# A change to a kernel

A Trainium2 kernel in raw Bass. Each change is traced through the code before it is run; then its result is given, and at the end why.

## The inputs

From the reference program:

~~~python
kernel_name = 'mk_perceiver_d2_seqx_r8_b15bf7'
~~~

The reference program's inputs, by name, type and shape:

~~~text
x: float32 [1, 64, 128]
ctx_1024: float32 [1, 6272, 128]
L0_xattn_Wq: float32 [128, 128]
L0_xattn_bq: float32 [128]
L0_xattn_Wk: float32 [128, 128]
L0_xattn_bk: float32 [128]
L0_xattn_Wv: float32 [128, 128]
L0_xattn_bv: float32 [128]
L0_xattn_Wo: float32 [128, 128]
L0_xattn_bo: float32 [128]
L0_attn_Wq: float32 [16, 64, 128]
L0_attn_bq: float32 [16, 64]
L0_attn_Wk: float32 [16, 64, 128]
L0_attn_bk: float32 [16, 64]
L0_attn_Wv: float32 [16, 64, 128]
L0_attn_bv: float32 [16, 64]
L0_attn_proj: float32 [1024, 128]
L0_ffn_router_w: float32 [128, 8]
L0_ffn_w1: float32 [8, 128, 128]
L0_ffn_w2: float32 [8, 128, 128]
L0_ffn_shared_gate_up: float32 [128, 256]
L0_ffn_shared_down: float32 [128, 128]
L0_ffn_shared_gate_w: float32 [128, 1]
L1_xattn_Wq: float32 [128, 128]
L1_xattn_bq: float32 [128]
L1_xattn_Wk: float32 [128, 128]
L1_xattn_bk: float32 [128]
L1_xattn_Wv: float32 [128, 128]
L1_xattn_bv: float32 [128]
L1_xattn_Wp: float32 [128, 128]
L1_xattn_bp: float32 [128]
L1_xattn_q_gamma: float32 [8]
L1_xattn_q_beta: float32 [8]
L1_xattn_k_gamma: float32 [8]
L1_xattn_k_beta: float32 [8]
L1_attn_qkv_w: float32 [384, 128]
L1_attn_qkv_b: float32 [384]
L1_attn_proj_w: float32 [128, 128]
L1_attn_proj_b: float32 [128]
L1_ffn_gate_w: float32 [128, 32]
L1_ffn_shared_gate_w: float32 [128, 256]
L1_ffn_shared_up_w: float32 [128, 256]
L1_ffn_shared_down_w: float32 [256, 128]
L1_ffn_routed_gate_w: float32 [32, 128, 256]
L1_ffn_routed_up_w: float32 [32, 128, 256]
L1_ffn_routed_down_w: float32 [32, 256, 128]
~~~

## The kernel

This version passes the check below. Parts that the changes do not touch are left out, as marked.

~~~python
from contextlib import ExitStack
import numpy as np
import concourse.bass as bass
from concourse import mybir
F32 = mybir.dt.float32
F32R = mybir.dt.float32r
U32 = mybir.dt.uint32
ALU = mybir.AluOpType
ACT = mybir.ActivationFunctionType
AX = mybir.AxisListType.X
AX2 = mybir.AxisListType.XY
P = 128
T = 64
D = 128
S = 6272
H = 16
DH = D // H
NG = 4
HG = H // NG
GC = HG * DH
GQ = HG * T
NT = S // P
BT = 4
NB = -(-NT // BT)
CW = BT * P
AUG = DH + 1
SH = 16
SD = 64
NP_ = SH // 2
E0, E1 = 8, 32
F0, F1 = 128, 256
EW = 3 * F1
EPS = 1e-5
XSCALE = DH ** -0.5
QROWS = P
XR = 3 * GC
HR = 64
HC = GC // 2
LO_Q, SHIFT, LO_K = HC, 2 * HC, 3 * HC
KC = [(0, 2), (2, 4), (4, 7), (7, 10), (10, NB)]
CTX_PIECES = [0, 512, 1536, 3072, 4608, S]
MAXN = 2 * NB
KEYS_AHEAD = 6
STEPS_OF_GROUP = [[0]] + [[b, b + 1] for b in range(1, NB, 2)]
MAX_BANKS = (4, 5, 7)
PROBS = 3
def slot_list():
    out = [("max", 1, 0), ("max", 1, 1), ("shift", 0, 0)]
    for g in range(1, NG):
        out += [("max", g, m) for m in range(2, MAXN)]
        if g + 1 < NG:
            out += [("max", g + 1, 0), ("max", g + 1, 1)]
        out += [("shift", g, 0)]
    return out
SLOTS = slot_list()
EARLY_SLOTS = 3
def slots_of_steps():
    out, at, blocks = [], EARLY_SLOTS, 0
    for g in range(NG):
        for step in STEPS_OF_GROUP:
            blocks += len(step)
            ahead = EARLY_SLOTS + 1 + -(-27 * blocks // NB)
            upto = min(len(SLOTS) - (blocks < (NG - 1) * NB), ahead)
            kind, _, m = SLOTS[upto - 1]
            upto -= kind == "max" and m % 2 == 0
            out.append(list(range(at, upto)))
            at = upto
    assert at == len(SLOTS)
    return out
STEP_SLOTS = slots_of_steps()
READS_OF_LAYER = NB + len(SLOTS)
def slots_before(l):
    return l * READS_OF_LAYER + NB
STEPS = 2 * (NB + 1)
DONE = {"out": 4, "ln1": 6, "qk": 10, "v": 14, "probs": 16, "z": 16, "ln2": 18, "ffn": 24, "h": STEPS, "ln3": STEPS}
ACT_DONE = {"ln1": 4, "v": 10, "exp": 10, "ln2": 16, "ffn": 18, "ln3": STEPS}
HI_DONE = {"scores": 3, "z": 5, "h": 9, "y": 11}
def v_schedule(c):
    done = [0, 0, 1, 1, 2, 2] + [2 + min(6, -(-2 * n // 3)) + max(0, 3 * (n - 8) // 4) for n in range(NB)] + [NB]
    at = c + KEYS_AHEAD
    return range(done[at - 1] if at else 0, done[at] if c + 1 < NB else NB)
def v_bank(l, c):
    return 2 + c % 2 if l == 0 else c % 4
def width(c):
    return min(CW, S - c * CW)
def tiles(i):
    return min(BT, NT - i * BT)
HE_CHUNKS = [(0, 2), (2, 8), (8, 16), (16, 24), (24, E1)]
FIRST = [("wk0", P, D), ("bk0", P, 1)]
EARLY = [("wv0", P, D), ("wq0x3", P, NG * XR), ("bq0x3", XR, NG), ("wo0", P, D)]
LATE = [("wqa", P, SH * SD), ("wka", P, SH * SD), ("wva", P, SH * SD), ("proja", P, NP_ * D),
        ("bqa", P, NP_), ("bka", P, NP_), ("bva", P, SH),
        ("w1", P, (E0 + 2) * F0), ("w2", P, E0 * D), ("sdown0", P, D), ("router0", P, E0 + 1)]
CONST = [("ident", P, P), ("avg", P, P), ("sel", P, 2 * AUG), ("fold", P, T),
         ("headmask", P, H), ("causal", P, T), ("iota", P, E1), ("cos", T, DH), ("sin", T, DH),
         ("qgb", QROWS, 2), ("kgb", P, 2), ("x", T, D)]
ROWS = [("bv0", T, D), ("bo0", T, D), ("bv1", T, D), ("bp1", T, D), ("bproj1", T, D), ("bqkv1", T, 3 * D)]
SMALL1 = [("wv1", P, D), ("wp1", P, D), ("wproj1", P, D), ("gate1", P, E1)]
RAW1 = [("wk1", P, D), ("wq1", P, D), ("cen", P, P), ("cen3", P, NG * XR), ("bk1", P, 1), ("bq1x3", XR, NG)]
TAIL1 = [("wqkv1", P, 3 * D), ("sgu1", P, 2 * F1), ("sdown1", P, 2 * D)]
PACKS = {"first": FIRST, "early": EARLY, "late": LATE, "const": CONST, "rows": ROWS, "small1": SMALL1, "raw1": RAW1, "tail1": TAIL1}
def words(pack):
    return sum(w for _, _, w in PACKS[pack])
NEAR = (3 * S - words("tail1")) // EW
assert (E1 - NEAR) * EW <= words("first") + words("early") + words("late")
def perceiver(nc, ctxT, packs, experts, out):
    with ExitStack() as ctx:
        def sb(name, shape, dt=F32):
            return ctx.enter_context(nc.sbuf_tensor(name, shape, dt))
        def sem(name):
            return ctx.enter_context(nc.semaphore(name))
        ps = ctx.enter_context(nc.psum_tensor("ps", [P, 8, 512], F32))
        arena = sb("arena", [P, 3 * S])
        ctx_sb, khi, klo = arena[:, 0:S], arena[:, S:2 * S], arena[:, 2 * S:3 * S]
        kst = sb("kst", [P, 2, S], F32R)
        qst = sb("qst", [P, NG, P], F32R)
        vaug = sb("vaug", [P, NT, H, AUG])
        prob = sb("prob", [P, PROBS, 2, BT * P])
        w0 = sb("w0", [P, words("first") + words("early") + words("late")])
        consts = sb("consts", [P, words("const")])
        rows = sb("rows", [T, words("rows")])
        small1 = sb("small1", [P, words("small1")])
        hmask = sb("hmask", [P, HG // 2])
        lowrow = sb("lowrow", [P, 1])
        wk1c = sb("wk1c", [P, D])
        rowsof = sb("rowsof", [P, P])
        bk1c = sb("bk1c", [P, 1])
        bk1g = sb("bk1g", [P, 1])
        bq1c = sb("bq1c", [P, NG])
        y = sb("y", [T, D])
        yT2 = sb("yT2", [P, 2 * T])
        attT = sb("attT", [P, T])
        avsb = sb("avsb", [P, GQ])
        eps_col = sb("eps_col", [P, 1])
        mx = sb("mx", [P, 2, NB])
        mneg = sb("mneg", [P, 2])
        mhl = sb("mhl", [P, 2, 2])
        st6 = sb("st6", [T, 6])
        mv = sb("mv", [T, 2])
        lnv = sb("lnv", [T, 1])
        rstd = sb("rstd", [T, 1])
        stat = sb("stat", [P, 4 * 16])
        idx8 = sb("idx8", [P, 8], U32)
        view = {}
        late_at = words("first") + words("early")
        base = {"first": (w0, 0), "early": (w0, words("first")), "late": (w0, late_at), "const": (consts, 0), "rows": (rows, 0),
                "small1": (small1, 0), "raw1": (w0, late_at),
                "tail1": (arena, NEAR * EW)}
# ... lines 149 to 157 left out
        scratch = flat[:, 2048:3072]
        wq0s, wq1s = flat[:, 0:NG * P], w0[:, 0:NG * P]
        q_a, q_b = scratch[:, 0:256], scratch[:, 256:512]
        sa_q, sa_k, sa_s = flat[:, 0:1024], flat[:, 1024:1536], flat[:, 1536:2048]
# ... lines 162 to 164 left out
        SL = (E0 + 2) // 2
        f0_sig, f0_h, f0_hT = (flat[:, k * SL * F0:(k + 1) * SL * F0] for k in range(3))
        vflat = vaug.rearrange("p t h a -> p (t h a)")
        f1_mask, f1_x, f1_h1 = (vflat[:, k * E1 * T:(k + 1) * E1 * T].rearrange("p (e q) -> p e q", e=E1) for k in range(3))
        f1_he = (f1_x, f1_h1)
        f1_u, f1_sig, f1_h = (flat[0:T, k * 2 * F1:(k + 1) * 2 * F1].rearrange("p (w f) -> p w f", w=2) for k in range(3))
        f1_hT, y2, f1_row = flat[:, 1536:1792], flat[:, 1792:1920], flat[:, 1920:1984]
        def expert(e):
            return arena[:, e * EW:(e + 1) * EW] if e < NEAR else w0[:, (e - NEAR) * EW:(e - NEAR + 1) * EW]
        in_pack = {n: sem("in_" + n) for n in PACKS}
        in_ctx = [sem(f"in_ctx{i}") for i in range(len(CTX_PIECES) - 1)]
        in_stack = [[[sem(f"in_stack{s}{k}{p}") for p in range(2)] for k in range(len(KC))] for s in range(2)]
        in_exp = [sem(f"in_exp{i}") for i in range(3)]
        zeroed = sem("zeroed")
        v_ones = sem("v_ones")
        ones_set = sem("ones_set")
        k_proj = sem("k_proj")
        k_full = sem("k_full")
        k_split = sem("k_split")
        k_sq = sem("k_sq")
        k_var = sem("k_var")
        k_rstd = sem("k_rstd")
        k_scaled = sem("k_scaled")
        v_proj = sem("v_proj")
        v_set = sem("v_set")
        q_ready = sem("q_ready")
        max_made = sem("max_made")
        max_read = sem("max_read")
        shift_cols = sem("shift_cols")
        shift_ready = sem("shift_ready")
        scores_done = sem("scores_done")
        exp_done = sem("exp_done")
        av_done = sem("av_done")
        acc_copied = sem("acc_copied")
        o_ready = sem("o_ready")
        dve_step = sem("dve_step")
        act_step = sem("act_step")
        out_stored = sem("out_stored")
        ln_var = sem("ln_var")
        ln_std = sem("ln_std")
        ln_y = sem("ln_y")
        ln_ps = sem("ln_ps")
        ln_yT = sem("ln_yT")
        once = {}
        def nth(tag):
            return int(tag[2:]) + 1
        def ev(name):
            if name not in once:
                once[name] = sem(name)
            return once[name]
        block = ctx.enter_context(nc.Block())
        def spread(copy, to, w, n):
            tv = to[:, 0:n * P].rearrange("k (g s j c) -> k g s j c", g=n, s=2, c=HC)
            wv = w[:, 0:n * XR].rearrange("k (g u c) -> k g u c", g=n, c=HC)
            for p in range(2):
                last = copy(tv[:, :, p], wv[:, :, p].unsqueeze(2).to_broadcast([P, n, HR // HC, HC]))
            return last
        def stack_half(queue, l, g, k, p):
            G = NG * l + g
            b0, b1 = KC[k]
            a, b = b0 * CW, min(b1 * CW, S)
            queue.wait_ge(k_split, l * NB + min(b1, NB))
            queue.wait_ge(ones_set, G % 2 + 1)
            if G >= 2:
                queue.wait_ge(scores_done, NB * (G - 2) + b1)
            for r, src in ((0, khi), (LO_Q, khi), (LO_K, klo)):
                to = HR * p + r
                queue.dma_start(kst[to:to + HC, G % 2, a:b].bitcast(F32),
                                src[g * GC + HC * p:g * GC + HC * (p + 1), a:b]).then_inc(in_stack[G % 2][k][p], 16)
        @block.sync
        def _(sp):
            def load(pack):
                t, at = base[pack]
                rmax = max(r for _, r, _ in PACKS[pack])
                sp.dma_start(t[0:rmax, at:at + words(pack)], packs[pack][0:rmax, :]).then_inc(in_pack[pack], 16)
            def stack(l, g, k):
                stack_half(sp, l, g, k, 0)
            def load_experts(i, e0, e1):
                t, at = (arena, e0 * EW) if e0 < NEAR else (w0, (e0 - NEAR) * EW)
                sp.dma_start(t[:, at:at + (e1 - e0) * EW], experts[:, e0 * EW:e1 * EW]).then_inc(in_exp[i], 16)
            def ctx_piece(i):
                a, b = CTX_PIECES[i], CTX_PIECES[i + 1]
                sp.dma_start(ctx_sb[:, a:b], ctxT[:, a:b]).then_inc(in_ctx[i], 16)
            load("first")
            for i in range(len(in_ctx)):
                ctx_piece(i)
                if i == 0:
                    load("early")
            ahead = 2
            for k in range(len(KC) + ahead):
                if k < len(KC):
                    stack(0, 0, k)
                if k >= ahead:
                    stack(0, 1, k - ahead)
            load("raw1")
            load("rows")
            load("small1")
            for g in (2, 3):
                for k in range(len(KC)):
                    stack(0, g, k)
            sp.wait_ge(ev("l1_weights"), 1)
            load("late")
            for g in range(2):
# ... lines 268 to 288 left out
        def _(pool):
            def stack(l, g, k):
                stack_half(pool, l, g, k, 1)
            nc.gpsimd.memset(kst[:, 0, :].bitcast(F32), 1.0).then_inc(ones_set, 1)
            pool.wait_ge(in_pack["const"], 16)
            spread(nc.gpsimd.tensor_copy, rowsof, ident, 1).then_inc(ev("spread0"), 1)
            pool.wait_ge(in_pack["early"], 16)
            spread(nc.gpsimd.tensor_copy, wq0s, view["wq0x3"], NG).then_inc(ev("wq0_spread"), 1)
            nc.gpsimd.memset(kst[:, 1, :].bitcast(F32), 1.0).then_inc(ones_set, 1)
            pool.wait_ge(ones_set, 2)
            nc.gpsimd.memset(vaug[:, :, :, DH], 1.0).then_inc(v_ones, 1)
# ... lines 300 to 307 left out
            pool.wait_ge(q_ready, 1)
            spread(nc.gpsimd.tensor_copy, rowsof, view["cen"], 1).then_inc(ev("spread1"), 1)
            for g in (2, 3):
                for k in range(len(KC)):
# ... lines 312 to 322 left out
            for g in range(1, NG):
                for k in range(len(KC)):
                    stack(1, g, k)
        @block.scalar
        def _(act):
            n = [0]
            def link(ins):
                n[0] += 1
                ins.then_inc(act_step, 1)
                act.wait_ge(act_step, n[0])
            act.dma_start(consts[:, :], packs["const"]).then_inc(in_pack["const"], 16)
            nc.scalar.preload_act_table_set("natural_log_exp_and_others")
            def v_out(l, c):
                k = tiles(c)
                act.wait_ge(v_proj, l * NB + c + 1)
                nc.scalar.activation(vaug[:, BT * c:BT * c + k, :, 0:DH],
                                     ps[:, v_bank(l, c), 0:k * D].rearrange("p (t h d) -> p t h d", t=k, h=H),
                                     ACT.Copy).then_inc(v_set, 1)
            def keys0(c):
                a, b = c * CW, c * CW + width(c)
                act.wait_ge(k_proj, c + 1)
                nc.scalar.activation(khi[:, a:b].bitcast(F32R), ps[:, c % 2, 0:width(c)], ACT.Identity,
                                     bias=view["bk0"]).then_inc(k_full, 1)
            key_step = [0]
            def keys_until(n):
                for step in range(key_step[0], n):
                    c = step // 2
                    if step % 2 == 0 and c < NB:
                        a, b = c * CW, c * CW + width(c)
                        act.wait_ge(k_proj, NB + c + 1)
                        nc.scalar.activation(klo[:, a:b], ps[:, c % 2, 0:width(c)], ACT.Identity, bias=bk1g[:, 0:1],
                                             scale=view["kgb"][:, 0:1])
                        nc.scalar.activation(khi[:, a:b], ps[:, c % 2, 0:width(c)], ACT.Square,
                                             bias=bk1c[:, 0:1]).then_inc(k_sq, 1)
                    if step % 2 and c >= 1:
                        v = (c - 1) % 2
                        a, b = (c - 1) * CW, (c - 1) * CW + width(c - 1)
                        act.wait_ge(k_var, c)
                        link(nc.scalar.activation(khi[:, a:b], ps[:, 2 + v, 0:b - a], ACT.Ln, bias=eps_col[:, 0:1]))
                        nc.scalar.activation(khi[:, a:b], khi[:, a:b], ACT.Exp, scale=-0.5).then_inc(k_rstd, 1)
                    key_step[0] = step + 1
            def exps(l):
                for g in range(NG):
                    for i in range(NB):
                        B = (NG * l + g) * NB + i
                        act.wait_ge(scores_done, B + 1)
                        if B >= PROBS:
                            act.wait_ge(av_done, B - PROBS + 1)
                        w = tiles(i) * P
                        b0 = 2 * (B % 2)
                        nc.scalar.activation(prob[:, B % PROBS, :, 0:w], ps[:, b0:b0 + 2, 0:w],
                                             ACT.Exp, scale=XSCALE).then_inc(exp_done, 1)
            def norm_std(tag):
                act.wait_ge(ln_var, nth(tag))
                link(nc.scalar.activation(lnv[:, 0:1], mv[:, 1:2], ACT.Ln, bias=eps_col[0:T, 0:1]))
                nc.scalar.activation(rstd[:, 0:1], lnv[:, 0:1], ACT.Exp, scale=-0.5).then_inc(ln_std, 1)
            act.wait_ge(ev("eps_set"), 1)
            norm_std("ln0")
            act.wait_ge(in_pack["first"], 16)
            for c in range(-KEYS_AHEAD, NB):
                if c + KEYS_AHEAD < NB:
                    keys0(c + KEYS_AHEAD)
                for v in v_schedule(c):
                    v_out(0, v)
            exps(0)
            act.wait_ge(ev("l1_weights"), 1)
            for s in range(2):
                for k in range(len(KC)):
                    for p in range(2):
                        act.wait_ge(in_stack[s][k][p], 48 * 2)
            keys_until(ACT_DONE["ln1"])
            norm_std("ln1")
            keys_until(ACT_DONE["v"])
            act.wait_ge(ev("sa0_shifted"), 1)
            nc.scalar.activation(sa_s[:], sa_s[:], ACT.Exp, scale=SD ** -0.5).then_inc(ev("sa0_exp"), 1)
            keys_until(ACT_DONE["exp"])
            act.wait_ge(ev("sa0_v"), 1)
            nc.scalar.activation(sa_v[0:T, :], ps[0:T, 4:6, :].rearrange("p a b -> p (a b)"),
                                 ACT.Copy).then_inc(ev("sa0_vs"), 1)
            keys_until(ACT_DONE["ln2"])
            norm_std("ln2")
            keys_until(ACT_DONE["ffn"])
            nc.scalar.preload_act_table_set("exp_and_others")
            act.wait_ge(ev("ffn0_negmax"), 1)
            nc.scalar.activation(stat[:, 0:E0], ps[:, 6, 0:E0], ACT.Exp, bias=stat[:, 8:9], accum_out=stat[:, 9:10])
            nc.scalar.activation(stat[:, 10:11], ps[:, 6, E0:E0 + 1], ACT.Tanh, scale=0.5).then_inc(ev("ffn0_exp"), 1)
            act.wait_ge(ev("ffn0_hidden"), 1)
            nc.scalar.activation(f0_sig[:], ps[:, 4:6, :].rearrange("p a b -> p (a b)")[:, 0:SL * F0],
                                 ACT.Tanh, scale=0.5).then_inc(ev("ffn0_sig"), 1)
            nc.scalar.preload_act_table_set("natural_log_exp_and_others")
            keys_until(ACT_DONE["ln3"])
            norm_std("ln3")
            keys_until(STEPS)
            for c in range(3):
                v_out(1, c)
            act.wait_ge(ev("q1_var"), 1)
            link(nc.scalar.activation(q_b, ps[:, 6, 256:256 + NG * T], ACT.Ln, bias=eps_col[:, 0:1]))
            nc.scalar.activation(q_b, q_b, ACT.Exp, scale=-0.5).then_inc(ev("q1_std"), 1)
            for c in range(3, NB):
# ... lines 422 to 438 left out
        def _(dve):
            n = [0]
            def link(ins):
                n[0] += 1
                ins.then_inc(dve_step, 1)
                dve.wait_ge(dve_step, n[0])
            V = nc.vector
            def norm(tag, copies=1):
                link(V.bn_stats(st6[:, :], x))
                V.bn_aggr(mv[:, :], st6[:, :]).then_inc(ln_var, 1)
                dve.wait_ge(ln_var, nth(tag))
                dve.wait_ge(ln_std, nth(tag))
                V.tensor_scalar(y[:, :], x, mv[:, 0:1], rstd[:, 0:1], ALU.subtract, ALU.mult).then_inc(ln_y, 1)
                dve.wait_ge(ln_ps, nth(tag))
                V.tensor_copy(yT2[:, 0:copies * T].rearrange("p (c t) -> p c t", t=T),
                              ps[:, 7, 0:T].unsqueeze(1).to_broadcast([P, copies, T])).then_inc(ln_yT, 1)
            def row_masks():
                V.tensor_reduce(lowrow[:, 0:1], ident.rearrange("p (s r) -> p s r", s=2)[:, :, LO_Q:LO_Q + HC], AX2, ALU.add, negate=True)
                heads = ident.rearrange("p (r h d) -> p r h d", h=2, d=DH)
                for h in range(HG // 2):
                    last = V.tensor_reduce(hmask[:, h:h + 1], heads[:, :, h, :], AX2, ALU.add)
                link(last)
                for p in range(2):
                    V.memset(hmask[HR * p + SHIFT:HR * p + SHIFT + HC, :], 0.0)
            def stack_queries(q):
                link(V.tensor_copy(q_b.bitcast(F32R), q))
                link(V.scalar_tensor_tensor(q_a, q_b, lowrow[:, 0:1], q, ALU.mult, ALU.add))
                qv = q_a.rearrange("p (g q) -> p g q", g=NG)
                for h in range(HG // 2):
                    last = V.tensor_scalar(qst[:, :, h * T:(h + 1) * T], qv, hmask[:, h:h + 1], None, ALU.mult)
                last.then_inc(q_ready, 1)
            def max_slot(l, s):
# ... lines 471 to 473 left out
                if kind == "shift":
                    for p in range(2):
                        r = HR * p + SHIFT
                        last = V.tensor_copy(qst[r:r + 2, g, :], ps[r:r + 2, bnk, p * P:(p + 1) * P])
                    last.then_inc(shift_ready, 1)
                    dve.wait_ge(shift_ready, NG * l + g + 1)
                    dve.sem_inc(max_read, 1)
                    return
                k, p = m // 2, m % 2
                V.reduce_max(mx[:, p, k:k + 1], ps[:, bnk, 0:width(k)], AX).then_inc(max_read, 1)
                if m == MAXN - 1:
                    shift(slots_before(l) + s + 1)
            def max_pair(l, k):
                dve.wait_ge(max_made, l * READS_OF_LAYER + k + 1)
                b0 = 4 + 2 * (k % 2)
                V.tensor_reduce(mx[:, :, k], ps[:, b0:b0 + 2, 0:width(k)], AX, ALU.max).then_inc(max_read, 1)
            def shift(reads):
                dve.wait_ge(max_read, reads)
                link(V.tensor_reduce(mneg[:, :], mx[:, :, :], AX, ALU.max))
                link(V.tensor_scalar(mneg[:, :], mneg[:, :], -1.0, None, ALU.mult))
                link(V.tensor_copy(mhl[:, :, 0].bitcast(F32R), mneg[:, :]))
                V.tensor_tensor(mhl[:, :, 1].bitcast(F32R), mneg[:, :], mhl[:, :, 0], ALU.subtract).then_inc(shift_cols, 1)
            def copy_acc(G):
                dve.wait_ge(av_done, NB * (G + 1))
                if G >= 1:
                    dve.wait_ge(o_ready, G)
                V.tensor_copy(avsb[:, :], ps[:, 6, 0:GQ]).then_inc(acc_copied, 1)
            key_step = [0]
            def keys_until(n):
                for c in range(key_step[0], min(n, NB)):
                    a, b = c * CW, c * CW + width(c)
                    dve.wait_ge(k_scaled, c + 1)
                    V.tensor_scalar(khi[:, a:b].bitcast(F32R), klo[:, a:b], view["kgb"][:, 1:2], None,
                                    ALU.add).then_inc(k_full, 1)
                    dve.wait_ge(k_full, NB + c + 1)
                    V.scalar_tensor_tensor(klo[:, a:b], klo[:, a:b], view["kgb"][:, 1:2], khi[:, a:b],
                                           ALU.add, ALU.subtract).then_inc(k_split, 1)
                    key_step[0] = c + 1
            def split(c):
                a, b = c * CW, c * CW + width(c)
                dve.wait_ge(k_full, c + 1)
                V.scalar_tensor_tensor(klo[:, a:b], ps[:, c % 2, 0:width(c)], view["bk0"], khi[:, a:b],
                                       ALU.add, ALU.subtract).then_inc(k_split, 1)
            def cross(l):
                G0 = NG * l
                for k in range(NB):
                    if l == 0 and k + KEYS_AHEAD < NB:
                        split(k + KEYS_AHEAD)
                    max_pair(l, k)
                shift(slots_before(l))
                for s in range(EARLY_SLOTS):
                    max_slot(l, s)
                for n, slots in enumerate(STEP_SLOTS):
                    g, j = divmod(n, len(STEPS_OF_GROUP))
                    for s in slots:
                        max_slot(l, s)
                    if j == 0 and g >= 1:
                        copy_acc(G0 + g - 1)
                    if l == 0 and g == NG - 1 and j == 1:
                        dve.wait_ge(ev("l1_wkps"), 1)
                        V.tensor_copy(wk1c[:, :], ps[:, 7, 0:D])
                        V.tensor_copy(bk1c[:, :], ps[:, 7, D:D + 1])
                        V.tensor_tensor(bk1g[:, :], ps[:, 7, D:D + 1], view["kgb"][:, 0:1], ALU.mult)
                        V.tensor_copy(bq1c[:, :], ps[:, 7, D + 1:D + 1 + NG]).then_inc(ev("l1_wk"), 1)
                        dve.wait_ge(ev("l1_wqps"), 1)
                        spread(V.tensor_copy, wq1s, ps[:, 5, :], NG).then_inc(ev("l1_weights"), 1)
                copy_acc(G0 + NG - 1)
            def cross_out(l, bv, bo, tag):
                dve.wait_ge(o_ready, NG * (l + 1))
                o = ps[0:T, 6, GQ:GQ + H * AUG].rearrange("p (h a) -> p h a", a=AUG)
                link(V.reciprocal(stat[0:T, 0:H], o[:, :, DH]))
                att = y[:, :].rearrange("p (h a) -> p h a", a=DH)
                link(V.tensor_tensor(att, o[:, :, 0:DH], stat[0:T, 0:H].unsqueeze(2).to_broadcast([T, H, DH]), ALU.mult))
                V.tensor_tensor(y[:, :], y[:, :], bv, ALU.add).then_inc(ev(f"{tag}_att"), 1)
                link(V.tensor_tensor(x, x, bo, ALU.add))
                dve.wait_ge(ev(f"{tag}_attps"), 1)
                V.tensor_copy(attT[:, :], ps[:, 6, 0:T]).then_inc(ev(f"{tag}_attT"), 1)
                dve.wait_ge(ev(f"{tag}_proj"), 1)
                link(V.tensor_tensor(x, ps[0:T, 6, 128:256], x, ALU.add))
            def shifted_scores(tag):
                s3 = sa_s[:].rearrange("p (j k) -> p j k", k=T)
                scores3 = ps[:, 6, :].rearrange("p (j k) -> p j k", k=T)
                dve.wait_ge(ev(f"{tag}_scores"), 1)
                link(V.tensor_reduce(stat[:, 0:8], scores3, AX, ALU.max))
                V.tensor_tensor(s3, scores3, stat[:, 0:8].unsqueeze(2).to_broadcast([P, 8, T]),
                                ALU.subtract).then_inc(ev(f"{tag}_shifted"), 1)
            def turned(tag, half):
                dve.wait_ge(ev(f"{tag}_pT"), half + 1)
                V.tensor_copy(sa_pT[0:T, half * 512:(half + 1) * 512], ps[0:T, 4 + half, :]).then_inc(ev(f"{tag}_pTs"), 1)
            V.memset(eps_col[:, :], EPS).then_inc(ev("eps_set"), 1)
            V.memset(ps[:, 6, :], 0.0).then_inc(zeroed, 1)
            dve.wait_ge(in_pack["const"], 16)
            norm("ln0")
            row_masks()
            dve.wait_ge(in_pack["first"], 16)
            split(0)
            dve.wait_ge(in_pack["early"], 16)
            dve.wait_ge(ev("q0_ps"), 1)
            stack_queries(ps[:, 6, 256:256 + NG * T])
            for c in range(1, KEYS_AHEAD):
                split(c)
            cross(0)
            dve.wait_ge(in_pack["rows"], 16)
            cross_out(0, view["bv0"], view["bo0"], "x0")
            norm("ln1")
            dve.wait_ge(ev("qbd_zero"), 1)
            dve.wait_ge(ev("sa0_q"), 1)
            q3 = sa_q[:].rearrange("p (j c) -> p j c", j=NP_)
            for hh in range(2):
                r = slice(64 * hh, 64 * hh + 64)
                V.tensor_tensor(q3[r, :, r], ps[r, 4, :].rearrange("p (j q) -> p j q", q=T),
                                view["bqa"][r].unsqueeze(2).to_broadcast([64, NP_, T]), ALU.add)
            V.tensor_tensor(sa_k[:].rearrange("p (j q) -> p j q", q=T), ps[:, 5, :].rearrange("p (j q) -> p j q", q=T),
                            view["bka"].unsqueeze(2).to_broadcast([P, NP_, T]), ALU.add).then_inc(ev("sa0_qk"), 1)
            keys_until(HI_DONE["scores"])
# ... lines 589 to 624 left out
            for k in range(SL):
                r = slice(0, P if k < SL - 1 else T)
                sl = f0_sig[r, k * F0:(k + 1) * F0]
                last = V.tensor_scalar(sl, sl, wt[r, k:k + 1], wt[r, k:k + 1], ALU.mult, ALU.add)
# ... lines 629 to 718 left out
            EC = 8
# ... lines 720 to 744 left out
        def _(pe):
            mm = nc.tensor.matmul
            def one(out_, lhsT, rhs, start=True, stop=True):
                return mm(out_, lhsT, rhs, start=start, stop=stop, skip_group_check=True)
            key_step = [0]
            def keys_until(n):
                for step in range(key_step[0], n):
                    c = step // 2
                    if step % 2 == 0 and c < NB:
                        key_chunk(1, c, wk1c[:, :])
                    if step % 2 and c >= 1:
                        var_chunk(c - 1)
                    key_step[0] = step + 1
            def keep_busy(n):
                for _ in range(n):
                    one(ps[:, 0, 0:2 * P], ident, view["sel"][:, 0:1].to_broadcast([P, 2 * P]))
            def yT_of(tag):
                pe.wait_ge(ln_y, nth(tag))
                nc.tensor.transpose(ps[:, 7, 0:T], y[:, :], ident[0:T, 0:T]).then_inc(ln_ps, 1)
                pe.wait_ge(ln_yT, nth(tag))
            def key_chunk(l, c, w):
                a, b = c * CW, c * CW + width(c)
                if l == 0:
                    for i in range(len(in_ctx)):
                        if CTX_PIECES[i] <= a < CTX_PIECES[i + 1]:
                            pe.wait_ge(in_ctx[i], 16)
                if c >= 2:
                    pe.wait_ge(k_split if l == 0 else k_sq, c - 1)
                one(ps[:, c % 2, 0:width(c)], w, ctx_sb[:, a:b]).then_inc(k_proj, 1)
            def var_chunk(c):
                a, b = c * CW, c * CW + width(c)
                pe.wait_ge(k_sq, c + 1)
                if c >= 2:
                    pe.wait_ge(k_rstd, c - 1)
                one(ps[:, 2 + c % 2, 0:width(c)], view["avg"], khi[:, a:b]).then_inc(k_var, 1)
            def v_chunk(l, c, w):
                ring = 2 if l == 0 else 4
                if c >= ring:
                    pe.wait_ge(v_set, l * NB + c + 1 - ring)
                for t in range(tiles(c)):
                    a = (BT * c + t) * P
                    last = one(ps[:, v_bank(l, c), t * D:(t + 1) * D], ctx_sb[:, a:a + P], w)
                last.then_inc(v_proj, 1)
            def stack_there(G, k):
                for j, (b0, b1) in enumerate(KC):
                    if b0 == k:
                        for p in range(2):
                            pe.wait_ge(in_stack[G % 2][j][p], 48 * (G // 2 + 1))
            def max_scores(G, k, p, bnk):
                a, b = k * CW, k * CW + width(k)
                r = slice(HR * p, HR * (p + 1))
                return one(ps[:, bnk, 0:width(k)], qst[r, G % NG, :], kst[r, G % 2, a:b])
            def max_slot(l, s):
                kind, g, m = SLOTS[s]
                bnk = MAX_BANKS[s % 3]
                if kind == "shift":
                    pe.wait_ge(shift_cols, NG * l + g + 1)
                elif m % 2 == 0:
                    stack_there(NG * l + g, m // 2)
                pe.wait_ge(max_read, slots_before(l) + max(0, s - 2))
                if kind == "shift":
                    for p in range(2):
                        r = HR * p + SHIFT
                        last = one(ps[r:r + 2, bnk, p * P:(p + 1) * P], mhl[:, p, :], ident)
                    last.then_inc(max_made, 1)
                else:
                    max_scores(NG * l + g, m // 2, m % 2, bnk).then_inc(max_made, 1)
            def max_pair(G, k):
                stack_there(G, k)
                if k >= 2:
                    pe.wait_ge(max_read, G // NG * READS_OF_LAYER + k - 1)
                for p in range(2):
                    last = max_scores(G, k, p, 4 + 2 * (k % 2) + p)
                last.then_inc(max_made, 1)
            def scores(G, i):
                B = NB * G + i
                if i == 0:
                    pe.wait_ge(shift_ready, G + 1)
                if B % (NG * NB) >= 2:
                    pe.wait_ge(exp_done, B - 1)
                for t in range(tiles(i)):
                    a = (BT * i + t) * P
                    for p in range(2):
                        r = slice(HR * p, HR * (p + 1))
                        last = one(ps[:, 2 * (B % 2) + p, t * P:(t + 1) * P], kst[r, G % 2, a:a + P], qst[r, G % NG, :])
                last.then_inc(scores_done, 1)
            def weighted(G, i):
                B = NB * G + i
                g = G % NG
                pe.wait_ge(exp_done, B + 1)
                if i == 0 and G >= 1:
                    pe.wait_ge(acc_copied, G)
                for p in range(2):
                    for t in range(tiles(i)):
                        h = HG * g + 2 * p
                        last = one(ps[32 * t:32 * t + 2 * AUG, 6, p * P:(p + 1) * P],
                                   vaug[:, BT * i + t, h:h + 2, :].rearrange("p h a -> p (h a)"),
                                   prob[:, B % PROBS, p, t * P:(t + 1) * P],
                                   start=(i == 0 and p == 0), stop=(i == NB - 1))
                last.then_inc(av_done, 1)
            def gather(G):
                g = G % NG
                pe.wait_ge(acc_copied, G + 1)
                for h in range(HG):
                    c = GQ + (HG * g + h) * AUG
                    last = one(ps[0:T, 6, c:c + AUG], avsb[:, h * T:(h + 1) * T],
                               view["sel"][:, (h % 2) * AUG:(h % 2 + 1) * AUG], start=False)
                last.then_inc(o_ready, 1)
            def cross(l):
                G0 = NG * l
                for s in range(EARLY_SLOTS):
                    max_slot(l, s)
                before = []
                for n, slots in enumerate(STEP_SLOTS):
                    g, j = divmod(n, len(STEPS_OF_GROUP))
                    here = [(G0 + g, i) for i in STEPS_OF_GROUP[j]]
                    left = list(slots)
                    for G, i in here:
                        scores(G, i)
                        upto = 2 if left and SLOTS[left[0]][0] == "max" else 3
                        for s in left[:upto]:
                            max_slot(l, s)
                        left = left[upto:]
                    for G, i in before:
                        weighted(G, i)
                    for s in left:
                        max_slot(l, s)
                    if j == 1 and g >= 1:
                        gather(G0 + g - 1)
                    if l == 0 and g == NG - 1 and j == 1:
                        pe.wait_ge(in_pack["raw1"], 16)
                        pe.wait_ge(max_read, READS_OF_LAYER)
                        one(ps[:, 7, 0:D], view["wk1"], view["cen"])
                        one(ps[:, 7, D:D + 1], view["cen"], view["bk1"])
                        pe.wait_ge(ev("spread1"), 1)
                        one(ps[:, 7, D + 1:D + 1 + NG], rowsof[0:XR, :],
                            view["bq1x3"]).then_inc(ev("l1_wkps"), 1)
                        one(ps[:, 5, 0:NG * XR], view["wq1"], view["cen3"]).then_inc(ev("l1_wqps"), 1)
                    before = here
                for G, i in before:
                    weighted(G, i)
                gather(G0 + NG - 1)
            def cross_out(w, tag):
                pe.wait_ge(ev(f"{tag}_att"), 1)
                nc.tensor.transpose(ps[:, 6, 0:T], y[:, :], ident[0:T, 0:T]).then_inc(ev(f"{tag}_attps"), 1)
                pe.wait_ge(ev(f"{tag}_attT"), 1)
                one(ps[0:T, 6, 128:256], attT[:, :], w).then_inc(ev(f"{tag}_proj"), 1)
            def causal_mask():
                one(ps[:, 6, :], ident, view["causal"].unsqueeze(1).to_broadcast([P, 8, T]), stop=False)
            def turn_probs(tag, ready, steps=0, busy=0):
                pe.wait_ge(ev(ready), 1)
                for j in range(8):
                    last = nc.tensor.transpose(ps[0:T, 4 + j // 4, (j % 4) * P:(j % 4 + 1) * P], sa_s[:, j * T:(j + 1) * T], ident)
                    if j % 4 == 3:
                        last.then_inc(ev(f"{tag}_pT"), 1)
                keys_until(steps)
                keep_busy(busy)
                pe.wait_ge(ev(f"{tag}_pTs"), 2)
            pe.wait_ge(in_pack["first"], 16)
            key_chunk(0, 0, view["wk0"])
            pe.wait_ge(in_pack["const"], 16)
            yT_of("ln0")
            pe.wait_ge(in_pack["early"], 16)
            pe.wait_ge(zeroed, 1)
            pe.wait_ge(ev("spread0"), 1)
            one(ps[:, 6, 256:256 + NG * T], rowsof[0:XR, :], view["bq0x3"].unsqueeze(2).to_broadcast([XR, NG, T]), stop=False)
            pe.wait_ge(ev("wq0_spread"), 1)
            for g in range(NG):
                last = one(ps[:, 6, 256 + g * T:256 + (g + 1) * T], wq0s[:, g * P:(g + 1) * P], yT[:, :], start=False, stop=(g == NG - 1))
            last.then_inc(ev("q0_ps"), 1)
            for c in range(-KEYS_AHEAD, NB):
                if 0 < c + KEYS_AHEAD < NB:
                    key_chunk(0, c + KEYS_AHEAD, view["wk0"])
                if c == 0:
                    pe.wait_ge(q_ready, 1)
                if c >= 0:
                    max_pair(0, c)
                for v in v_schedule(c):
                    v_chunk(0, v, view["wv0"])
            pe.wait_ge(v_set, NB)
            pe.wait_ge(v_ones, 1)
            pe.wait_ge(ones_set, 2)
            cross(0)
            keys_until(DONE["out"])
            cross_out(view["wo0"], "x0")
            keys_until(DONE["ln1"])
            yT_of("ln1")
# ... lines 932 to 979 left out
            for e in range(E0 + 1):
                hh, k = e // SL, e % SL
                last = one(ps[0:T, 4, 0:D], f0_hT[:, k * P + hh * T:k * P + hh * T + T],
                           view["w2"][:, e * D:(e + 1) * D] if e < E0 else view["sdown0"], start=(e == 0), stop=(e == E0))
            last.then_inc(ev("ffn0_y"), 1)
            keys_until(STEPS)
# ... lines 986 to 990 left out
            for g in range(NG):
                last = one(ps[:, 6, g * T:(g + 1) * T], wq1s[:, g * P:(g + 1) * P], yT[:, :])
            last.then_inc(ev("q1_ps"), 1)
            pe.wait_ge(k_rstd, NB)
# ... lines 995 to 1076 left out
def _constants():
    c = {}
    head = np.arange(P) // DH
    same = (head[:, None] == head[None, :]).astype(np.float32) / DH
    cen = np.eye(P, dtype=np.float32) - same
    c["ident"] = np.eye(P, dtype=np.float32)
    c["avg"] = same
    c["cen"] = cen
    c["cen3"] = np.concatenate([np.tile(cen[:, g * GC:(g + 1) * GC], (1, 3)) for g in range(NG)], axis=1)
    r = np.arange(P) % 32
    c["sel"] = (r[:, None] == np.arange(2 * AUG)[None, :]).astype(np.float32)
    c["fold"] = (np.arange(P)[:, None] % T == np.arange(T)[None, :]).astype(np.float32)
    c["hmask"] = ((np.arange(QROWS)[:, None] % GC) // DH == np.arange(HG)[None, :]).astype(np.float32)
    c["headmask"] = (head[:, None] == np.arange(H)[None, :]).astype(np.float32)
    q, k = np.arange(P)[:, None] % T, np.arange(T)[None, :]
    c["causal"] = np.where(k > q, np.float32(-1e30), np.float32(0)).astype(np.float32)
    c["iota"] = np.tile(np.arange(E1, dtype=np.float32), (P, 1))
# ... lines 1094 to 1098 left out
    c["sin"] = np.concatenate([-sin, sin], axis=1)
    return c
def _blocks(w, n):
    return w.reshape(n, P, -1).transpose(1, 0, 2).reshape(P, -1)
def _layout(i):
    a = dict(_constants())
    rep = lambda v: np.broadcast_to(v[None, :], (T, v.shape[0]))
    g3 = lambda w: np.concatenate([np.tile(w[:, g * GC:(g + 1) * GC], (1, 3)) for g in range(NG)], axis=1)
    b3 = lambda b: np.tile(b.reshape(NG, GC).T, (3, 1))
# ... lines 1108 to 1114 left out
    a["bva"] = np.tile(i["L0_attn_bv"].T, (2, 1))
# ... lines 1116 to 1124 left out
    a["wv1"], a["wp1"] = i["L1_xattn_Wv"].T, i["L1_xattn_Wp"].T
    a["wk1"], a["wq1"] = i["L1_xattn_Wk"], i["L1_xattn_Wq"]
    a["bk1"], a["bq1x3"] = i["L1_xattn_bk"].reshape(P, 1), b3(i["L1_xattn_bq"])
    gb = np.stack([np.tile(i["L1_xattn_q_gamma"], H), np.tile(i["L1_xattn_q_beta"], H)], axis=1)
    a["qgb"] = gb[:QROWS]
    a["kgb"] = np.stack([np.tile(i["L1_xattn_k_gamma"], H), np.tile(i["L1_xattn_k_beta"], H)], axis=1)
# ... lines 1131 to 1145 left out
    experts = np.concatenate([gate, up, down], axis=2).reshape(P, E1 * EW)
    return np.ascontiguousarray(i["ctx_1024"][0].T), packs, np.ascontiguousarray(experts)
def kernel(**inputs):
    import concourse.bacc as _bacc
    from concourse.bass_utils import run_bass_kernel_spmd as _run
    i = {k: np.asarray(v) for k, v in inputs.items()}
    ctxT, packs, experts = _layout(i)
    arrays = {"in_ctxT": ctxT, "in_experts": experts, **{"in_" + n: a for n, a in packs.items()}}
    nc = _bacc.Bacc("TRN2", target_bir_lowering=False, num_devices=1)
    aps = {n: nc.dram_tensor(n, a.shape, mybir.dt.from_np(a.dtype), kind="ExternalInput").ap() for n, a in arrays.items()}
    out = nc.dram_tensor("out", (T, D), F32, kind="ExternalOutput").ap()
    perceiver(nc, aps["in_ctxT"], {n: aps["in_" + n] for n in packs}, aps["in_experts"], out)
    r = _run(nc, [arrays], core_ids=[0])
    return r.results[0]["out"].reshape(1, T, D)
~~~

## The check

Each version is built for the chip and then run in the instruction-level simulator with its race detector on. The run must end, and the outputs must be finite and agree with the reference within bounds. A version can fail by a data race, a semaphore race, a deadlock, NaN or inf, wrong values, a read of memory that it has not written, or a refusal by the build. The simulator fills memory that was never written with NaN and refuses most reads of bytes that still belong to an earlier tile.

## Change 1, to the kernel above

~~~diff
--- before.py
+++ after.py
@@ -44,6 +44,9 @@
 STEPS_OF_GROUP = [[0]] + [[b, b + 1] for b in range(1, NB, 2)]
 MAX_BANKS = (4, 5, 7)
 PROBS = 3
+LAST = (NG - 1) * NB
+def score_pair(b):
+    return 2 * (b % 2) if b < LAST else (2 * (LAST % 2), 4, 2 - 2 * (LAST % 2))[(b - LAST) % 3]
 def slot_list():
     out = [("max", 1, 0), ("max", 1, 1), ("shift", 0, 0)]
     for g in range(1, NG):
@@ -96,7 +99,7 @@
          ("qgb", QROWS, 2), ("kgb", P, 2), ("x", T, D)]
 ROWS = [("bv0", T, D), ("bo0", T, D), ("bv1", T, D), ("bp1", T, D), ("bproj1", T, D), ("bqkv1", T, 3 * D)]
 SMALL1 = [("wv1", P, D), ("wp1", P, D), ("wproj1", P, D), ("gate1", P, E1)]
-RAW1 = [("wk1", P, D), ("wq1", P, D), ("cen", P, P), ("cen3", P, NG * XR), ("bk1", P, 1), ("bq1x3", XR, NG)]
+RAW1 = [("wk1", P, D), ("wq1", P, D), ("cen", P, P), ("bk1", P, 1), ("bq1x3", XR, NG)]
 TAIL1 = [("wqkv1", P, 3 * D), ("sgu1", P, 2 * F1), ("sdown1", P, 2 * D)]
 PACKS = {"first": FIRST, "early": EARLY, "late": LATE, "const": CONST, "rows": ROWS, "small1": SMALL1, "raw1": RAW1, "tail1": TAIL1}
 def words(pack):
@@ -213,9 +216,9 @@
                 once[name] = sem(name)
             return once[name]
         block = ctx.enter_context(nc.Block())
-        def spread(copy, to, w, n):
+        def spread(copy, to, w, n, step=XR):
             tv = to[:, 0:n * P].rearrange("k (g s j c) -> k g s j c", g=n, s=2, c=HC)
-            wv = w[:, 0:n * XR].rearrange("k (g u c) -> k g u c", g=n, c=HC)
+            wv = w[:, 0:n * step].rearrange("k (g u c) -> k g u c", g=n, c=HC)
             for p in range(2):
                 last = copy(tv[:, :, p], wv[:, :, p].unsqueeze(2).to_broadcast([P, n, HR // HC, HC]))
             return last
@@ -369,7 +372,7 @@
                         if B >= PROBS:
                             act.wait_ge(av_done, B - PROBS + 1)
                         w = tiles(i) * P
-                        b0 = 2 * (B % 2)
+                        b0 = score_pair(g * NB + i)
                         nc.scalar.activation(prob[:, B % PROBS, :, 0:w], ps[:, b0:b0 + 2, 0:w],
                                              ACT.Exp, scale=XSCALE).then_inc(exp_done, 1)
             def norm_std(tag):
@@ -536,7 +539,7 @@
                         V.tensor_tensor(bk1g[:, :], ps[:, 7, D:D + 1], view["kgb"][:, 0:1], ALU.mult)
                         V.tensor_copy(bq1c[:, :], ps[:, 7, D + 1:D + 1 + NG]).then_inc(ev("l1_wk"), 1)
                         dve.wait_ge(ev("l1_wqps"), 1)
-                        spread(V.tensor_copy, wq1s, ps[:, 5, :], NG).then_inc(ev("l1_weights"), 1)
+                        spread(V.tensor_copy, wq1s, ps[:, 7, 2 * D:3 * D], NG, GC).then_inc(ev("l1_weights"), 1)
                 copy_acc(G0 + NG - 1)
             def cross_out(l, bv, bo, tag):
                 dve.wait_ge(o_ready, NG * (l + 1))
@@ -820,13 +823,16 @@
                 B = NB * G + i
                 if i == 0:
                     pe.wait_ge(shift_ready, G + 1)
-                if B % (NG * NB) >= 2:
-                    pe.wait_ge(exp_done, B - 1)
+                b = B % (NG * NB)
+                if b == LAST + 1:
+                    pe.wait_ge(max_read, (G // NG + 1) * READS_OF_LAYER)
+                elif b >= 2:
+                    pe.wait_ge(exp_done, B - 1 if b <= LAST else B - 2)
                 for t in range(tiles(i)):
                     a = (BT * i + t) * P
                     for p in range(2):
                         r = slice(HR * p, HR * (p + 1))
-                        last = one(ps[:, 2 * (B % 2) + p, t * P:(t + 1) * P], kst[r, G % 2, a:a + P], qst[r, G % NG, :])
+                        last = one(ps[:, score_pair(b) + p, t * P:(t + 1) * P], kst[r, G % 2, a:a + P], qst[r, G % NG, :])
                 last.then_inc(scores_done, 1)
             def weighted(G, i):
                 B = NB * G + i
@@ -879,7 +885,7 @@
                         pe.wait_ge(ev("spread1"), 1)
                         one(ps[:, 7, D + 1:D + 1 + NG], rowsof[0:XR, :],
                             view["bq1x3"]).then_inc(ev("l1_wkps"), 1)
-                        one(ps[:, 5, 0:NG * XR], view["wq1"], view["cen3"]).then_inc(ev("l1_wqps"), 1)
+                        one(ps[:, 7, 2 * D:3 * D], view["wq1"], view["cen"]).then_inc(ev("l1_wqps"), 1)
                     before = here
                 for G, i in before:
                     weighted(G, i)
~~~

### Trace

1. The diff, hunk by hunk.
- `LAST = 39` and `score_pair(b)`: choose the PSUM bank pair for a score block of a layer.
- `RAW1` drops `cen3`: the `raw1` pack in `w0` shrinks by 384 words.
- `spread(..., step=XR)`: the source stride per group becomes a parameter.
- `exps`: `b0 = score_pair(g * NB + i)`.
- DVE `cross`: the source of `wq1s` moves from bank 5 to `ps[:, 7, 2 * D:3 * D]`, with step `GC`.
- PE `scores`: new waits on `max_read` and `exp_done`; the bank comes from `score_pair(b)`.
- PE `cross`: the `wq1` product uses `cen` (128 columns) and goes to bank 7, columns 256:384.

2. Constants. S=6272 gives NT=49, NB=13 and LAST=39, with LAST%2=1. For b<39 the pair starts at 0 or 2 by parity. For b=39, 40, 41, 42, 43 it starts at 2, 4, 0, 2, 4; the last, b=51, gives (51-39)%3=0, so 2. Layer 1 has B=52+b, and 52 is even, so the old `2 * (B % 2)` agrees with the new value for b<=39. ACT passes `g * NB + i` and PE passes `B % 52`, the same number. Both engines use the same pair.

3. Are pairs 0 and 2 reused too early? b=39 takes pair 2, last used by b=37; its wait `B - 1` covers exps through B-2=37. b=41 takes pair 0, last used by 38; its wait `B - 2` covers through B-3=38. b=42 takes pair 2 after 39, and B-3=39. b=43 takes pair 4 after 40. At b=51 the previous user of pair 2 is 48, again B-3. The exps run in order on ACT, each incrementing at its completion. Closed by `exp_done, B - 1 if b <= LAST else B - 2`.

4. Are banks 4 and 5 free at b=40? `SLOTS` has 3 + 27 + 27 + 25 = 82 entries, so READS_OF_LAYER=95. At the last step of g=2, blocks=39, the subtraction is 0, and `ahead` is 3+1+81=85, so `upto`=82: every slot is issued before group 3. Slot 81 is the group-3 shift, in bank MAX_BANKS[0]=4. DVE waits `shift_ready` and then does `dve.sem_inc(max_read, 1)`, so 13+82=95 is reached only after the copy out of bank 4 completed. The wait `(G // NG + 1) * READS_OF_LAYER` is 95 in layer 0 and 190 in layer 1. `max_slot` is partly left out, but the printed increments give this total. Banks 4 and 5 are free of max readers.

5. Can the new wait hang? The `max_read` increments come from DVE slots up to n=20, ahead of `copy_acc(G0 + 2)` at n=21. PE issued those slots before b=39. For b=41, `exp_done` must cover b=38, whose exp needs the weighted product of b=35, issued well before. `weighted` of b=37 and 38 is issued after `scores` of b=39. No cycle.

6. After the cross, layer-1 `key_chunk` writes banks 0 and 1 with no exp wait for c<2. PE first passes `weighted` of b=51, which waits `exp_done, B + 1`, so all reads of score banks are over. This holds for banks 4 and 5 too.

7. Is the narrower product the same weight? `cen3` was `np.tile(cen[:, g*GC:(g+1)*GC], (1, 3))` per group, and `spread` read only u=0,1 of six 16-column pieces. With step GC=32, u counts 2, and the pieces are `cen` columns 32g to 32g+31, the same values. The view 128 = 4·2·16 is legal. The destination layout of 512 columns is unchanged. `cen` is covered by `in_pack["raw1"]`, waited on before the product. The pack assembly in `_layout` is left out; the printed `packs` size follows `words`.

8. Bank 7 layout: 0:128 holds wk1, 128 holds bk1, 129:133 holds bq1 and 256:384 holds wq1. Columns are disjoint and each product is a single start/stop matmul, so clearing `has_written` over the bank loses no data. The Trainium skill's page "PSUM — Partial Sum Buffer" says only the bits are cleared. Values would be right if nothing collides.

9. Who else touches bank 7 while wq1 is written? PE runs:
`one(ps[:, 7, D + 1:D + 1 + NG], ...).then_inc(ev("l1_wkps"), 1)`, then directly `one(ps[:, 7, 2 * D:3 * D], view["wq1"], view["cen"]).then_inc(ev("l1_wqps"), 1)`. Nothing sits between them.
DVE runs `dve.wait_ge(ev("l1_wkps"), 1)`, then `V.tensor_copy(wk1c[:, :], ps[:, 7, 0:D])`, two reads of column 128 and one of 129:133, and only after those `dve.wait_ge(ev("l1_wqps"), 1)`.
At `l1_wkps`=1 DVE may begin reading bank 7 on all 128 partitions, while PE is free to write columns 256:384 of bank 7 on the same partitions.

10. Does any line order the pair? The PE write waits on no DVE event issued after `l1_wkps`; `l1_wk` is incremented only after the four reads and PE does not wait on it here. The `max_read` wait precedes the earlier products and concerns older reads. DVE does not wait for `l1_wqps` until its reads have been issued. Neither direction is ordered. Before the change the second product went to bank 5, so the overlap was between different banks.

11. Do disjoint columns close it? The same PSUM page of the Trainium skill states that TensorE writes against VectorE reads of one bank and quadrant collide whether or not the bytes are the same, and asks for semaphores by bank × quadrant. All four quadrants are shared here. The printed code elsewhere separates engines by bank: `turn_probs` lets DVE read bank 4 while PE fills bank 5, and `copy_acc` is fenced on bank 6 by `acc_copied` on PE's side. The suspicion stands: an unordered same-bank access.

12. Remaining places: the `spread` read of columns 256:384 waits `l1_wqps`, and no later PE write to bank 7 appears before `yT_of("ln1")`, which follows `ln_y` on DVE after those reads. ACT reads banks 4 and 5 at b=40 while DVE reads only bank 7 and, for `copy_acc`, bank 6. No further conflict.

13. Weighing: the bank rotation, waits and narrower weights hold. The one fault is the `wq1` matmul writing bank 7 while DVE's `wk1c`, `bk1c`, `bk1g` and `bq1c` instructions read it after `l1_wkps`. It lacks order on every schedule, and the matmul follows the signal directly, so an overlap is likely. The forecast is a race report of the PSUM bank kind in layer 0, group 3, step j=1; the remaining doubt is whether a detector that compares only bytes would let the disjoint columns through.

Verdict before the run: it fails with a data race (chance of passing: 25 in 100).

### Result

The version failed with a data race.

~~~text
PsumBankConflict: PSUM bank conflict (core 0): DVE READ(ps) and the earlier PE WRITE(ps) both use PSUM bank 7, partitions 0-31, and nothing orders them: the earlier instruction is PE instruction #816 and engine DVE is only synchronized with PE instructions through #815.
Prior Instruction I-3121 :  PE Matmult out=[dt.float32@ps_set+3840:[[4096, 128], [1, 128]]] in=[dt.float32@w0_set+1029:[[7342, 128], [1, 128]], dt.float32@w0_set+901:[[7342, 128], [1, 128]]] start_tensor_calc=True stop_tensor_calc=True tile_size=(128, 128) tile_position=(0, 0)  update:S[l1_wqps]++1
Current Instruction I-1453 : DVE TensorCopy wait:S[l1_wkps]>=1 out=[dt.float32@wk1c_set:[[128, 128], [1, 128]]] in=[dt.float32@ps_set+3584:[[4096, 128], [1, 128]]] 
~~~

## Trying a fix

Steps 9 to 11 found this: PE #816, the `wq1` product signalling `l1_wqps`, writes bank 7 while the `wk1c` copy, synchronized only through #815 by `l1_wkps`, reads it. DVE must wait for `l1_wqps` before its first bank 7 read; this covers all four readers.

~~~diff
--- before.py
+++ after.py
@@ -535,9 +535,9 @@
                     if l == 0 and g == NG - 1 and j == 1:
                         dve.wait_ge(ev("l1_wkps"), 1)
+                        dve.wait_ge(ev("l1_wqps"), 1)
                         V.tensor_copy(wk1c[:, :], ps[:, 7, 0:D])
                         V.tensor_copy(bk1c[:, :], ps[:, 7, D:D + 1])
                         V.tensor_tensor(bk1g[:, :], ps[:, 7, D:D + 1], view["kgb"][:, 0:1], ALU.mult)
                         V.tensor_copy(bq1c[:, :], ps[:, 7, D + 1:D + 1 + NG]).then_inc(ev("l1_wk"), 1)
-                        dve.wait_ge(ev("l1_wqps"), 1)
                         spread(V.tensor_copy, wq1s, ps[:, 7, 2 * D:3 * D], NG, GC).then_inc(ev("l1_weights"), 1)
                 copy_acc(G0 + NG - 1)
~~~

Both bank 7 signals now precede every DVE read of these products. PE issues the `wq1` product right after the signalled one and waits for nothing from DVE between them, so no cycle arises. Banks, counts and values stay as traced, and the later `yT_of("ln1")` write still follows `ln_y`. The remaining risk is a second conflict behind the first, around the rotated pairs in banks 4 and 5 or in left-out lines. Chance of passing: 91 in 100.

The patched version passed the check.

The run confirms that the checker finds no remaining fault with both waits ahead of the `wk1c` copy; the patched version was not run on a chip. This cures the fault: PE's program is unchanged, and DVE waits for the `wq1` product before any of the four reads. It gives up the overlap of those reads with that product, which the kernel before the change allowed between two banks. The wait on DVE's side is one way to order the pair, though the try says that DVE must wait: by the printed lines, a PE wait for `l1_wk` before the `wq1` product would order them too. That variant was not run. The rotation and the narrower product stay, and the printed lines show no other place to mend.

## Why change 1 failed

The deciding rule is order per bank × quadrant, not per address. The checker enforces it, and the Trainium skill's page "PSUM — Partial Sum Buffer" states it. Before the change the `wq1` product went to bank 5, and that separation protected the same early signal.

On a chip, an actual overlap raises `PSUM_COLLISION` and can give wrong read data, by the PSUM page. Whether these two would overlap in time was not run.

The trace in hindsight. Steps 9 to 11 decided it: they hold on the early `l1_wkps`, the missing order in both directions, and the bank rule that disjoint columns do not escape.

The counts recompute: 82 slots, 95 reads per layer, `upto` 82 at 39 blocks, and pairs 2, 4, 0, 2, 4 from b=39.

The result settles step 13's doubt about a detector that compares only bytes: the checker tracks banks. The patched version passes with the `score_pair` rotation and the narrower `wq1` product unchanged, which supports both in the simulator, though neither was run alone. Step 4 rested partly on the left-out lines of `max_slot`, and step 7 on the left-out pack assembly in `_layout`.

To carry over. When a matmul output moves into a PSUM bank that another engine reads, check that a semaphore wait orders each matmul against each read of the same bank and quadrant: either the reader waits for the matmul, or PE waits for the read before it issues the matmul. This holds even where the columns are disjoint.
